# A change to a kernel

A Trainium2 kernel in Tile. Each change is traced through the code before it is run; then its result is given, and at the end why.

## The inputs

From the reference program:

~~~python
kernel_name = 'mk_adaln_d2_jaxref_r8_28c836'
~~~

The reference program's inputs, by name, type and shape:

~~~text
L0_attn_x: float32 [8, 256, 128]
L0_attn_w_qkv: float32 [384, 128]
L0_attn_w_gated: float32 [128, 128]
L0_attn_w_proj: float32 [128, 128]
L0_attn_gn_weight: float32 [128]
L0_attn_gn_bias: float32 [128]
L0_ffn_Wg: float32 [128, 8]
L0_ffn_W1: float32 [8, 128, 512]
L0_ffn_b1: float32 [8, 512]
L0_ffn_W2: float32 [8, 512, 128]
L0_ffn_b2: float32 [8, 128]
L0_c: float32 [8, 128]
L0_wmod: float32 [128, 768]
L1_attn_Wq: float32 [128, 128]
L1_attn_Wk: float32 [128, 128]
L1_attn_Wv: float32 [128, 128]
L1_attn_Wo: float32 [128, 128]
L1_ffn_router_w: float32 [8, 128]
L1_ffn_router_b: float32 [8]
L1_ffn_gate_w: float32 [8, 512, 128]
L1_ffn_up_w: float32 [8, 512, 128]
L1_ffn_down_w: float32 [8, 128, 512]
L1_c: float32 [8, 128]
L1_wmod: float32 [128, 768]
~~~

## The kernel

This version passes the check below. Parts that the changes do not touch are left out, as marked.

~~~python
from contextlib import ExitStack
import numpy as np
import concourse.bass as bass
import concourse.tile as tile
from concourse import mybir
from concourse.masks import make_causal_mask, make_identity
from concourse._compat import with_exitstack
FP = mybir.dt.float32
BF = mybir.dt.bfloat16
I32 = mybir.dt.int32
U32 = mybir.dt.uint32
AF = mybir.ActivationFunctionType
ALU = mybir.AluOpType
AX = mybir.AxisListType
P = 128
B, T, C = 8, 256, 128
NH, HD = 16, 8
NE, FF = 8, 512
NFC = FF // P
G = 4
GT = B * T // G
# ... lines 22 to 28 stand in the diff
EPS = 1e-5
SA, CA, SB, CB = range(4)
MOD_ORDER = (0, 1, 3, 4, 2, 5)
PACE = {
    "a0.kt": 3, "a0.rstd": 3, "a0.xn": 2, "a1.hT": 2, "a1.k": 2, "a1.q": 3, "a1.rstd": 2,
    "a1.stats": 0, "a1.turn": 2, "a1.xn": 0, "att.sums": 2, "att.weights": 0, "blanks": 2,
    "c0.begin": 2, "c0.gw": 3, "c1.begin": 8, "c1.gather": 2, "c1.out": 3, "c1.scale": 2,
    "cl.begin": 4, "cl.pp": 0, "e1.behind": 2, "head10": 0, "head13": 2, "head3": 0, "head9": 0,
    "mod.rows": 2, "n.pp": 0, "n.q": 2, "n.rstd": 2, "op.first": 4, "op.max": 3, "op.place": 0,
    "op.project": 0, "r0.count": 0, "r0.hot": 0, "r0.logits": 0, "r0.rstd": 4, "r0.top": 0,
    "r0.xn": 0, "r1.count": 0, "r1.logits": 0, "r1.rstd": 4, "ret.scores": 2, "ret.sums": 2,
}
@with_exitstack
def kernel_body(
    ctx: ExitStack,
    tc: tile.TileContext,
    x_in: bass.AP,
    l0_w: bass.AP,
    l0_gn: bass.AP,
    l0_wg: bass.AP,
    l0_ew: bass.AP,
    l0_b2: bass.AP,
    l0_c: bass.AP,
    l0_wmod: bass.AP,
    l1_w: bass.AP,
    l1_wr: bass.AP,
    l1_br: bass.AP,
    l1_ew: bass.AP,
    l1_c: bass.AP,
    l1_wmod: bass.AP,
    rope: bass.AP,
    headcols: bass.AP,
    headdiag: bass.AP,
    headpairs: bass.AP,
    out: bass.AP,
):
    nc = tc.nc
    const = ctx.enter_context(tc.tile_pool(name="const", bufs=1))
    ew = ctx.enter_context(tc.tile_pool(name="ew", bufs=6))
    wk = ctx.enter_context(tc.tile_pool(name="wk", bufs=2))
    sm = ctx.enter_context(tc.tile_pool(name="sm", bufs=3))
    ps = ctx.enter_context(tc.tile_pool(name="ps", bufs=2, space=bass.MemoryType.PSUM))
    def load(name, src, tag=None):
        t = const.tile(list(src.shape), FP, tag=tag or name, name=name)
# ... lines 73 to 77 left out
    xg.append(load("x0", x_view[0]))
# ... lines 79 to 82 left out
    for g in range(1, G):
        xg.append(load(f"x{g}", x_view[g]))
    cols_sb = load("cols", headcols)
    diag_sb = load("diag", headdiag)
    pairs_sb = load("pairs", headpairs)
    gn_sb = load("gn", l0_gn)
    wg_sb = load("wg", l0_wg)
    b2_sb = load("b2", l0_b2)
    c1_sb = load("c1", l1_c)
    wmod1_sb = load("wmod1", l1_wmod, "wmod")
    w1a_sb = load("w1a", l1_w)
# ... lines 94 to 103 stand in the diff
    nc.vector.tensor_copy(ident16, ident)
    cmask = const.tile([P, P], BF, tag="cmask", name="cmask")
    make_causal_mask(nc, cmask, mask_val=-1e30)
    tri = const.tile([P, P], FP, tag="tri", name="tri")
    nc.gpsimd.memset(tri, 1.0)
    nc.gpsimd.affine_select(
        out=tri, in_=tri, compare_op=ALU.is_ge, fill=0.0, base=0,
        pattern=[[1, P]], channel_multiplier=-1,
    )
    mhalf = const.tile([P, NTL], FP, tag="mhalf", name="mhalf")
    nc.gpsimd.memset(mhalf, -0.5)
    iota = const.tile([P, NE], FP, tag="iota", name="iota")
    nc.gpsimd.iota(iota, pattern=[[1, NE]], base=0, channel_multiplier=0,
# ... lines 117 to 129 stand in the diff
        vtiles.append(vzt)
        vz.append(vzt[:, : 4 * P].rearrange("p (j c) -> p j c", j=4))
        vd.append(
            vzt.rearrange("p (j x) -> p j x", x=P + HD)[:, :, :P]
            .rearrange("p j (i m) -> p j i m", i=4)[:, :, :, :HD]
        )
    ones16 = const.tile([P, P], BF, tag="ones16", name="ones16")
    zmax, tag_no = [], [0]
    for u in range(2):
        zmax.append(const.tile([P, 4, 4, 32], BF, tag=f"zmax{u}", name=f"zmax{u}"))
    def bank(tag, name):
        return ps.tile([P, 512], FP, tag=tag, name=name, bufs=NSC if tag == "sc" else 8 - NSC)
    sides = []
    def tick():
        for side in list(sides):
            if next(side, True):
                sides.remove(side)
    def hop(step):
        for _ in range(PACE.get(step, 1)):
            yield
    def ticks(step):
        for _ in range(PACE.get(step, 1)):
            tick()
    def settle():
        while sides:
            tick()
    def blanks():
# ... lines 157 to 159 left out
        nc.gpsimd.memset(ones16, 1.0)
        nc.gpsimd.memset(before16, 1.0)
        nc.gpsimd.affine_select(
            out=before16, in_=before16, compare_op=ALU.is_gt, fill=0.0, base=0,
            pattern=[[1, P]], channel_multiplier=-1,
        )
        nc.gpsimd.memset(upto, 1.0)
        nc.gpsimd.affine_select(
# ... lines 168 to 186 stand in the diff
    made = {}
    def modulation(layer, c_sb, wmod_sb):
        sc = const.tile([P, B], FP, tag=f"sc{layer}", name=f"sc{layer}")
        nc.scalar.activation(sc, c_sb, AF.Silu)
        yield from hop("mod.silu")
        pm = bank("sc", f"pmod{layer}")
        pmv = pm[:, : 4 * B].rearrange("p (s b) -> p s b", s=4)
        for s in range(4):
            nc.tensor.matmul(pmv[:, s, :], lhsT=wmod_sb[:, s, :], rhs=sc, start=True, stop=True)
        mod = const.tile([P, 4, B], FP, tag=f"mod{layer}", name=f"mod{layer}")
        nc.vector.tensor_copy(mod, pmv)
        for s in (CA, CB):
            nc.vector.tensor_scalar(mod[:, s, :], mod[:, s, :], 1.0, None, ALU.add)
        gates = const.tile([P, B, 2, P], FP, tag=f"gates{layer}", name=f"gates{layer}")
        rows = const.tile([P, B, 2, P], FP, tag="rows", name=f"rows{layer}")
        made[layer] = (mod, gates, rows)
        for b in range(0, B, 2):
            yield from hop("mod.next")
            if b % 4 == 0:
                scb = wk.tile([P, 4, P], FP, tag="hm", name=f"scb{layer}_{b}")
                nc.vector.tensor_copy(scb, sc[:, b : b + 4].unsqueeze(2).to_broadcast([P, 4, P]))
                yield from hop("mod.scb")
            pg = bank("sc", f"pg{layer}_{b}")
            for n in range(2):
                nc.tensor.matmul(
                    pg[:, n * 256 : (n + 1) * 256], lhsT=scb[:, b % 4 + n, :],
                    rhs=wmod_sb[:, 4:6, :], start=True, stop=True,
                )
            sign = wk.tile([P, 512], FP, tag="t1", name=f"sign{layer}_{b}")
            nc.vector.tensor_scalar(sign, pg, 0.0, 0.5, ALU.is_ge, ALU.subtract)
            size = wk.tile([P, 512], FP, tag="t2", name=f"size{layer}_{b}")
            nc.scalar.activation(size, pg, AF.Abs, scale=2.0)
            nc.vector.scalar_tensor_tensor(
                gates[:, b : b + 2].rearrange("p b s c -> p (b s c)"),
                size, 0.5, sign, ALU.max, ALU.mult,
            )
            yield from hop("mod.rows")
            pr = bank("sc", f"pr{layer}_{b}")
            for n in range(2):
                nc.tensor.matmul(
                    pr[:, n * 256 : (n + 1) * 256], lhsT=scb[:, b % 4 + n, :],
                    rhs=wmod_sb[:, 2:4, :], start=True, stop=True,
                )
            prv = pr.rearrange("p (b s c) -> p b s c", b=2, s=2)
            nc.scalar.copy(rows[:, b : b + 2, 0, :], prv[:, :, 0, :])
            nc.scalar.activation(rows[:, b : b + 2, 1, :], prv[:, :, 1, :], AF.Identity, bias=1.0)
    def transposed(key, tiles):
        pt = bank("sc", f"pt_{key}")
        for t, src in enumerate(tiles):
            nc.tensor.transpose(pt[:, t * P : (t + 1) * P], src, ident)
        return pt
    def inv_std(key, var, n):
        ve = sm.tile([P, n], FP, tag=f"ve{n}", name=f"ve_{key}")
        nc.vector.tensor_scalar(ve, var, EPS, None, ALU.add)
        rstd = sm.tile([P, n], FP, tag=f"rstd{n}", name=f"rstd_{key}")
        nc.gpsimd.tensor_tensor(rstd, ve, mhalf[:, :n], ALU.pow)
        return rstd
    def modulated_norm(key, g, layer, shift, scale, got, hm=None):
        st = sm.tile([P, NTL, 6], FP, tag="lnst", name=f"lnst_{key}", bufs=2)
        mv = sm.tile([P, NTL, 2], FP, tag="lnmv", name=f"lnmv_{key}")
# ... lines 247 to 254 left out
        for n in range(2):
            for t in (2 * n, 2 * n + 1):
                nc.vector.tensor_scalar(
                    xn[:, t, :], xg[g][:, t, :], mv[:, t, 0:1], rstd[:, t : t + 1],
                    ALU.subtract, ALU.mult,
                )
            if hm is not None:
                b, rows = 2 * g + n, made[layer][2]
                part = hm[:, 2 * n : 2 * n + 2, :]
                sc, sh = (rows[:, b, i, :].unsqueeze(1).to_broadcast([P, 2, P]) for i in (1, 0))
                nc.gpsimd.tensor_tensor(part, xn[:, 2 * n : 2 * n + 2, :], sc, ALU.mult)
                nc.gpsimd.tensor_tensor(part, part, sh, ALU.add)
# ... lines 267 to 269 left out
        hT = wk.tile([P, GT], FP, tag="hT", name=f"hT_{key}", bufs=3)
# ... lines 271 to 277 left out
        got.append(hT)
        yield from hop(f"{key[:2]}.hT")
    def by_channel(name, w, hT):
        p = bank("sc", name)
        nc.tensor.matmul(p, lhsT=w, rhs=hT, start=True, stop=True)
        return p
    def by_token(name, hT, w):
        p = bank("sc", name)
# ... lines 286 to 291 left out
    def add_gated(key, g, gates, which, y, tmp=None, add=nc.gpsimd):
        if tmp is None:
            tmp = wk.tile([P, NTL, P], FP, tag="t3", name=f"res_{key}", bufs=1)
        for n in range(2):
            gt = gates[:, 2 * g + n, which, :].unsqueeze(1).to_broadcast([P, 2, P])
            nc.vector.tensor_tensor(
                tmp[:, 2 * n : 2 * n + 2, :], y[:, 2 * n : 2 * n + 2, :], gt, ALU.mult
            )
        add.tensor_tensor(xg[g], xg[g], tmp, ALU.add)
    def masked(name, src):
        nc.gpsimd.affine_select(
            out=src, in_=src, compare_op=ALU.is_ge, fill=0.0, base=0,
            pattern=[[0, 4], [1, P]], channel_multiplier=-1,
        )
    def placed(name, tag, src):
        z = wk.tile([P, 4, T], FP, tag=tag, name=name)
        for j in range(4):
            col = cols_sb[:, 0, j : j + 1]
            if j % 2 == 0:
                nc.scalar.activation(z[:, j, :], src, AF.Copy, scale=col)
            else:
                nc.gpsimd.tensor_scalar(z[:, j, :], src, col, 1.0, ALU.mult, ALU.mult)
        return z
# ... lines 315 to 321 stand in the diff
        both = sm.tile([P, HT + 1, NE], BF, tag="both", name=f"both_{key}", bufs=2)
        nc.gpsimd.memset(both[:, HT, :], 0.0)
        lg = sm.tile(sh, FP, tag="lg", name=f"lg_{key}", bufs=2)
        mx = sm.tile(sh, FP, tag="mx", name=f"mx_{key}", bufs=2)
        mi = sm.tile(sh, U32, tag="mi", name=f"mi_{key}", bufs=2)
        for u in range(HG):
            g = HG * half + u
            while g not in ready:
# ... lines 330 to 332 left out
            hm = wk.tile([P, NTL, P], FP, tag="hm", name=f"hm_{key}_{u}")
            yield from modulated_norm(f"{key}_{u}", g, layer, SB, CB, got, hm)
            (hT,) = got
            p = bank("sc", f"plg_{key}_{u}")
            pv = p[:, : NTL * NE].rearrange("p (t e) -> p t e", t=NTL)
            for t in range(NTL):
                nc.tensor.matmul(
                    pv[:, t, :], lhsT=hT[:, t * P : (t + 1) * P], rhs=wr, start=True, stop=True
# ... lines 341 to 347 stand in the diff
            else:
                nc.vector.tensor_tensor(
                    lg[:, tiles, :], pv, bias.unsqueeze(1).to_broadcast([P, NTL, NE]), ALU.add
                )
            for t in range(u * NTL, (u + 1) * NTL):
                nc.vector.max(mx[:, t, :], lg[:, t, :])
                nc.vector.max_index(mi[:, t, :], mx[:, t, :], lg[:, t, :])
            yield from hop(f"r{layer}.top")
        at = sm.tile([P, 2, HT], FP, tag="at", name=f"at_{key}", bufs=2)
        nc.vector.tensor_copy(at, mi[:, :, 0:2].rearrange("p t k -> p k t"))
        pick = wk.tile([P, 2, HT, NE], FP, tag="pick", name=f"pick_{key}")
        for k in range(2):
            nc.vector.tensor_tensor(
                pick[:, k], iota.unsqueeze(1).to_broadcast(sh),
                at[:, k, :].unsqueeze(2).to_broadcast(sh), ALU.is_equal,
            )
        nc.vector.tensor_tensor(both[:, :HT, :], pick[:, 0], pick[:, 1], ALU.add)
        w = sm.tile([P, 4, HT], FP, tag="w2", name=f"w2_{key}")
        d, e = w[:, 2, :], w[:, 3, :]
        nc.vector.tensor_tensor(d, mx[:, :, 1], mx[:, :, 0], ALU.subtract)
        yield from hop(f"r{layer}.both")
        nc.scalar.activation(e, d, AF.Exp)
        pc = bank("sc", f"pc_{key}")[:, : (HT + 1) * NE].rearrange("p (t e) -> p t e", e=NE)
        nc.tensor.matmul(pc, lhsT=before16, rhs=both, start=True, stop=False, skip_group_check=True)
        for t in range(HT):
            nc.tensor.matmul(
                pc[:, t + 1 :, :], lhsT=ones16,
                rhs=both[:, t, :].unsqueeze(1).to_broadcast([P, HT - t, NE]),
                start=False, stop=(t == HT - 1), skip_group_check=True,
            )
        yield from hop(f"r{layer}.count")
        nc.vector.tensor_scalar(d, e, 1.0, None, ALU.add)
        nc.vector.reciprocal(w[:, 0, :], d)
# ... lines 381 to 389 stand in the diff
        nc.vector.tensor_tensor(big, upto, need.unsqueeze(1).to_broadcast([P, NE, NE]), ALU.mult)
        ends = sm.tile([P, NE], FP, tag="ends", name=f"ends_{key}", bufs=2)
# ... lines 392 to 403 stand in the diff
        )
        slot_f = sm.tile([P, 2, HT], FP, tag="slf", name=f"slf_{key}", bufs=2)
        nc.vector.tensor_reduce(slot_f, mine, AX.X, ALU.add)
        slot = sm.tile([P, 2, HT], I32, tag="slot", name=f"slot_{key}")
        nc.vector.tensor_copy(slot, slot_f)
        row = sm.tile([P, 2, HT], I32, tag="row", name=f"row_{key}", bufs=2)
        nc.vector.tensor_tensor(row, slot, low_bits, ALU.bitwise_and)
        part = sm.tile([P, 2, 2, HT], FP, tag="part", name=f"part_{key}")
        nc.vector.tensor_copy(part[:, 1], row)
# ... lines 413 to 435 stand in the diff
        for t in range(HT + 2):
            if t < HT:
                for k in range(2):
                    hot = sm.tile([P, P], BF, tag="hot", name=f"hot_{key}_{k}_{t}", bufs=4)
                    nc.vector.tensor_scalar(
                        hot, row16, part[:, 1, k, t : t + 1], None, ALU.is_equal
# ... lines 442 to 448 stand in the diff
                        pown, lhsT=hots[2 * (t - 2) + k], rhs=owner[:, :, k, t - 2, :],
                        start=(t == 2 and k == 0), stop=(t == HT + 1 and k == 1),
# ... lines 451 to 552 stand in the diff
        yield from hop(f"c{layer}.begin")
        gates = made[layer][1]
        if layer == 0:
            gw = wk.tile([P, 2, HT, NE], FP, tag="mine", name=f"gw_{key}", bufs=1)
            for k in range(2):
                nc.vector.tensor_tensor(
                    gw[:, k], pick[:, k], w[:, k, :].unsqueeze(2).to_broadcast([P, HT, NE]),
                    ALU.mult,
                )
            nc.vector.tensor_tensor(gw[:, 0], gw[:, 0], gw[:, 1], ALU.add)
            yield from hop("c0.gw")
        yks, accs = {}, []
        for at in range(HT + 2):
            u, t = divmod(at, NTL)
            if at < HT:
                if t == 0:
                    accs.append(wk.tile([P, NTL, P], FP, tag="y0", name=f"acc_{key}_{u}"))
                yk = wk.tile([P, 2, P], FP, tag="yk", name=f"yk_{key}_{at}", bufs=4)
# ... lines 571 to 577 stand in the diff
                    )
                    if k == 0:
                        yield from hop(f"c{layer}.gather")
            if at >= 2:
                u, t = divmod(at - 2, NTL)
                if layer == 0 and t == NTL - 2:
                    pw = bank("sc", f"pw_{key}_{u}")
                    for j in range(NTL):
                        nc.tensor.transpose(
                            pw[:NE, j * P : (j + 1) * P], gw[:, 0, u * NTL + j, :], ident
                        )
                    gwT = wk.tile([P, GT], FP, tag="t3", name=f"gwT_{key}_{u}", bufs=1)[:NE, :]
                    nc.scalar.copy(gwT, pw[:NE, :])
                yk, acc = yks[at - 2], accs[u]
                nc.scalar.activation(
                    acc[:, t, :], yk[:, 0, :], AF.Copy, scale=w[:, 0, at - 2 : at - 1]
# ... lines 594 to 597 left out
            nc.vector.scalar_tensor_tensor(
                acc[:, t, :], yk[:, 1, :], w[:, 1, at - 2 : at - 1], acc[:, t, :],
                ALU.mult, ALU.add,
# ... lines 601 to 603 left out
            g = HG * half + u
            if layer == 0:
                pb = by_token(f"pb_{key}_{u}", gwT, b2_sb)
                yield from hop("c0.b2")
                nc.vector.tensor_tensor(acc, acc, pb, ALU.add)
            add_gated(f"{key}_{u}", g, gates, 1, acc, acc, add)
# ... lines 610 to 613 left out
    def rotated(name, w, ws, hT, tab):
        t1 = wk.tile([P, 2, T], FP, tag="t1", name=f"{name}_1")
        t2 = wk.tile([P, 2, T], FP, tag="t2", name=f"{name}_2")
        for dst, wt, i in ((t1, w, tab), (t2, ws, tab + 1)):
            p = by_channel(f"p{name}{i}", wt, hT).rearrange("p (b t) -> p b t", b=2)
            nc.vector.tensor_tensor(
                dst, p, rope_sb[:, i, :].unsqueeze(1).to_broadcast([P, 2, T]), ALU.mult
            )
        r = wk.tile([P, GT], FP, tag=name[0] + "r", name=name)
        nc.gpsimd.tensor_tensor(r.rearrange("p (b t) -> p b t", b=2), t1, t2, ALU.add)
        return r
    def retention(groups, finished):
        grp, row = {}, {}
        rows = [(g, n) for g in groups for n in range(2)]
        def project(g):
# ... lines 629 to 639 left out
            S = wk.tile([P, 2, P], FP, tag="S", name=f"S_{key}")
            grp[g] = (hT, qr, kr, v, S, y)
            yield from hop("a0.v")
            pk = bank("sc", f"pk_{key}")
# ... lines 644 to 648 left out
            pS = bank("sc", f"pS_{key}")
# ... lines 650 to 654 left out
            nc.vector.tensor_tensor(
                S, pS[:, : 2 * P].rearrange("p (b c) -> p b c", b=2),
                diag_sb[:, 0, :].unsqueeze(1).to_broadcast([P, 2, P]), ALU.mult,
# ... lines 658 to 663 left out
        def scores(at, c):
# ... lines 665 to 668 left out
            for i in range(4):
                part = slice(32 * i, 32 * i + 32)
                sc = bank("sc", f"rs_{g}_{n}_{c}_{i}").rearrange("p (j t) -> p j t", j=4)
                nc.tensor.matmul(
                    sc, lhsT=kr[part, t0 : t0 + P], rhs=z[part, :, c * P : (c + 1) * P],
                    start=True, stop=True,
                )
                scs.append(sc)
            for i in range(4):
                a = wk.tile([P, 4, P], FP, tag="a", name=f"a_{g}_{n}_{c}_{i}", bufs=8)
                if i % 2 == 0:
                    nc.vector.tensor_tensor(
                        a, scs[i], tri.unsqueeze(1).to_broadcast([P, 4, P]), ALU.mult
# ... lines 682 to 685 left out
                as_.append(a)
            return as_
        def sums(at, c, as_):
            g, n = rows[at]
            qr, S, y = grp[g][1], grp[g][4], grp[g][5]
            py = bank("y", f"pr_{g}_{n}_{c}")[:, :P]
            if c == 1:
                t0 = n * T + P
                nc.tensor.matmul(
                    py, lhsT=S[:, n, :], rhs=qr[:, t0 : t0 + P], start=True, stop=False,
                    skip_group_check=True,
                )
            for j in range(4):
                for i in range(4):
                    part = slice(32 * i, 32 * i + 32)
                    nc.tensor.matmul(
                        py[part, :], lhsT=vz[2 * n + c][:, j, part], rhs=as_[i][:, j, :],
                        start=(c == 0 and j == 0), stop=(j == 3), skip_group_check=True,
                    )
            nc.scalar.copy(y[:, n, c * P : (c + 1) * P], py)
# ... lines 706 to 708 left out
        def normed(g, n):
# ... lines 710 to 712 left out
            if n == 0:
                gn[g] = (
                    sm.tile([P, 2, 6], FP, tag="gnst", name=f"gnst_{key}", bufs=2),
                    sm.tile([P, 2, 2], FP, tag="gnmv", name=f"gnmv_{key}"),
# ... lines 717 to 759 left out
        for step, _ in enumerate(project(groups[0])):
# ... lines 761 to 763 left out
        for at, (g, n) in enumerate(rows):
# ... lines 765 to 780 left out
    def hidden0(tag, we, xT):
        h = wk.tile([P, NFC, P], FP, tag="hs", name=f"h_{tag}", bufs=3)
        for half in range(2):
# ... lines 784 to 798 left out
    class Attention:
# ... lines 800 to 847 left out
        def maxima(self, at, c, k):
# ... lines 849 to 853 left out
            for i in range(4):
                sc = bank("sc", f"sm_{tag}_{i}").rearrange("p (j s) -> p j s", j=4)
                if k == c:
                    nc.tensor.matmul(
                        sc, lhsT=ident16, rhs=cmask.unsqueeze(1).to_broadcast([P, 4, P]),
# ... lines 859 to 862 left out
            for i in range(4):
                part = slice(32 * i, 32 * i + 32)
# ... lines 865 to 876 left out
            if k == c:
# ... lines 878 to 881 left out
                rest = sm.tile([P, 4, 4], FP, tag="nrest", name=f"nr_{tag}", bufs=2)
# ... lines 883 to 889 left out
                pt = ps.tile([P, 4, P], BF, tag="sc", name=f"pz_{g}_{n}_{c}", bufs=NSC)
# ... lines 891 to 898 left out
        def weights(self, at, c, k):
# ... lines 900 to 903 left out
            for i in range(4):
                part = slice(32 * i, 32 * i + 32)
                sc = bank("sc", f"se_{tag}_{i}").rearrange("p (j t) -> p j t", j=4)
                nc.tensor.matmul(sc, lhsT=ones16[part, :], rhs=m[part, :, :], start=True, stop=False)
                scs.append(sc)
            s0 = n * T + k * P
            for i in range(4):
                part = slice(32 * i, 32 * i + 32)
                nc.tensor.matmul(
                    scs[i], lhsT=kp[part, s0 : s0 + P], rhs=qz[part, :, c * P : (c + 1) * P],
                    start=False, stop=True,
                )
            for i in range(4):
# ... lines 917 to 920 left out
                es.append(e)
            return es
        def sums(self, at, c, k, es):
            g, n = self.rows[at]
            row = self.row[at]
            if k == 0:
                row["yd"] = bank("y", f"yd_{g}_{n}_{c}")[:, : 2 * P].rearrange(
# ... lines 928 to 940 left out
            if k == c:
                ys_sb = wk.tile([P, 2, P], FP, tag="ydc", name=f"ydc_{g}_{n}_{c}")
                nc.scalar.copy(ys_sb, yd)
                sides.append(self.close(g, n, c, ys_sb))
        def close(self, g, n, c, ys_sb):
            yield from hop("cl.begin")
            pn = bank("sc", f"pn_{g}_{n}_{c}")[:, : 2 * P].rearrange("p (i t) -> p i t", i=2)
# ... lines 948 to 957 left out
            nc.vector.tensor_tensor(self.grp[g][3][:, t0 : t0 + P], pn[:, 0, :], rs, ALU.mult)
# ... lines 959 to 964 left out
        def opening(self):
            self.empty_v()
            for at in (0, 1):
                g, n = self.rows[at]
                if n == 0:
                    yield from self.project(g)
                yield from hop("op.project")
                self.place_k(at)
                yield from hop("op.place")
                if at == 0:
                    yield from hop("op.first")
                    for c, k in ROUNDS:
                        self.maxima(0, c, k)
                        yield from hop("op.max")
                        self.max_rows()
                    self.place_q(0)
            yield from self.project(self.rows[2][0])
        def run(self):
            last = None
            rows = self.rows
            for at in range(len(rows)):
                nxt, prep = at + 1, at + 2
                if prep + 1 < len(rows) and rows[prep + 1][1] == 0:
                    sides.append(self.project(rows[prep + 1][0]))
                for r, (c, k) in enumerate(ROUNDS):
# ... lines 990 to 1005 left out
    def hidden1(tag, we, xT):
        pg = bank("sc", f"pg_{tag}").rearrange("p (f t) -> p f t", f=NFC)
        pu = bank("sc", f"pu_{tag}").rearrange("p (f t) -> p f t", f=NFC)
        for i, p in enumerate((pg, pu)):
            for fc in range(NFC):
                nc.tensor.matmul(
                    p[:, fc, :], lhsT=we[:, i * FF + fc * P : i * FF + (fc + 1) * P], rhs=xT,
# ... lines 1013 to 1015 left out
        nc.scalar.activation(sg, pg, AF.Silu)
        h = wk.tile([P, NFC, P], FP, tag="hs", name=f"h_{tag}", bufs=3)
        nc.vector.tensor_tensor(h, pu, sg, ALU.mult)
        return h
    with tc.manual_schedule():
        sides.append(modulation(0, c0_sb, wmod0_sb))
        sides.append(blanks())
        kept, mixed, attended = set(), set(), set()
# ... lines 1024 to 1041 stand in the diff
            sides.append(routing(half, 1, attended, wr_sb, br_sb))
        attn.run()
        while 1 not in begin:
# ... lines 1045 to 1053 stand in the diff
    f = np.float32
    p = np.arange(P)
    head, dim = p // HD, p % HD
    half = (dim // 2 * 2).astype(f)
    t = np.arange(T, dtype=f)
    inv_freq = (f(1.0) / f(10000.0) ** (half / f(HD))).astype(f)
    angle = (inv_freq[:, None] * t[None, :]).astype(np.float64)
    cos, sin = np.cos(angle), np.sin(angle)
    base = ((half + f(0.4) * f(HD)) / f(1.4 * HD)).astype(np.float64)
    power = (np.arange(T) - T // 2) / 512.0
    scale = base[:, None] ** power[None, :]
# ... lines 1065 to 1069 left out
    rope = np.stack([cos * fq, sign * sin * fq, cos * fk, sign * sin * fk], axis=1).astype(f)
    place = (head[:, None] % 4 == np.arange(4)[None, :]).astype(np.float64)
    cols = np.stack([place, place * HD**-0.5], axis=1).astype(f)
    same = (head[:, None] == head[None, :]).astype(np.float64)
    diag = np.stack([same, same / HD], axis=1).astype(f)
    pairs = np.zeros((P, 2, 2, P))
    for c in range(P):
        at = 32 * (c // 32) + 16 * (c // HD % 2)
# ... lines 1078 to 1080 left out
def _laid_out(i):
    a = {k: np.asarray(v) for k, v in i.items()}
    pairs = np.arange(C) ^ 1
    wq, wk, wv = np.split(a["L0_attn_w_qkv"], 3, axis=0)
    l0_w = [wq.T, wq[pairs].T, wk.T, wk[pairs].T, wv.T, a["L0_attn_w_gated"].T, a["L0_attn_w_proj"].T]
    l1_w = [a[f"L1_attn_{n}"].T for n in ("Wq", "Wk", "Wv", "Wo")]
    def mods(w):
        return w.reshape(C, 6, C)[:, list(MOD_ORDER), :]
    return {
        "x_in": a["L0_attn_x"].reshape(B * T, C),
        "l0_w": np.stack(l0_w, axis=1),
        "l0_gn": np.stack([a["L0_attn_gn_weight"], a["L0_attn_gn_bias"]], axis=1),
        "l0_wg": a["L0_ffn_Wg"],
        "l0_ew": np.concatenate(
            [
                a["L0_ffn_W1"],
                a["L0_ffn_b1"].reshape(NE, NFC, P).transpose(0, 2, 1),
                a["L0_ffn_W2"].reshape(NE, NFC, P, C).transpose(0, 2, 1, 3).reshape(NE, P, FF),
            ],
            axis=2,
# ... lines 1101 to 1104 left out
        "l1_w": np.stack(l1_w, axis=1),
        "l1_wr": a["L1_ffn_router_w"].T,
        "l1_br": a["L1_ffn_router_b"],
        "l1_ew": np.concatenate(
            [
                a["L1_ffn_gate_w"].transpose(0, 2, 1),
                a["L1_ffn_up_w"].transpose(0, 2, 1),
                a["L1_ffn_down_w"].reshape(NE, C, NFC, P).transpose(0, 3, 2, 1).reshape(NE, P, FF),
            ],
            axis=2,
# ... lines 1115 to 1119 left out
def kernel(**inputs):
# ... lines 1121 to 1124 left out
    for name, a in _laid_out(inputs).items():
        a = np.ascontiguousarray(a)
        arrays[f"in_{name}_dram"] = a
        args.append(
            nc.dram_tensor(
# ... lines 1130 to 1132 left out
    args.append(nc.dram_tensor("out_0_dram", (B * T, C), FP, kind="ExternalOutput").ap())
# ... lines 1134 to 1136 left out
    return r.results[0]["out_0_dram"].reshape(B, T, C)
~~~

## The check

Each version is built for the chip and then run in the instruction-level simulator with its race detector on. The run must end, and the outputs must be finite and agree with the reference within bounds. A version can fail by a data race, a semaphore race, a deadlock, NaN or inf, wrong values, a read of memory that it has not written, or a refusal by the build. The simulator fills memory that was never written with NaN and refuses most reads of bytes that still belong to an earlier tile. Tile gives a tile its slot at its first write; tiles of one tag take their slots in the order in which the code first writes them, while other ready work may be reordered; a deadlock over slots is found when the kernel is built.

## Change 1, to the kernel above

~~~diff
--- before.py
+++ after.py
@@ -22,7 +22,14 @@
 NTL = GT // P
 HG = 2
 HT = HG * NTL
+NB = (2 * G * NTL * P + NE * (P - 1)) // P
+EARLY = -(-(2 * HT * P - NE * (P - 1)) // P)
 NS = (2 * HT * P + NE * (P - 1)) // P
+LATE = NB - EARLY
+CHUNKS = [(j, min(j + 3, EARLY)) for j in range(0, EARLY, 3)]
+CHUNKS += [(j, min(j + NTL, NS)) for j in range(EARLY, NS, NTL)]
+CHUNKS += [(j, min(j + NTL, NB)) for j in range(NS, NB, NTL)]
+CHUNK_OF = {j: q for q, (a, b) in enumerate(CHUNKS) for j in range(a, b)}
 W0 = 2 * FF + NFC
 AHEAD = 16
 NSC = 7
@@ -94,10 +101,8 @@
     wr_sb = load("wr", l1_wr)
     br_sb = const.tile([P, NE], FP, tag="br", name="br_sb")
     nc.sync.dma_start(out=br_sb, in_=l1_br.partition_broadcast(P))
-    xs, ys = [], []
-    for half in range(G // HG):
-        xs.append(tc.dram_tile([HT * P, C], FP, name=f"xs{half}"))
-        ys.append(tc.dram_tile([NS * P, C], FP, name=f"ys{half}"))
+    xs = tc.dram_tile([G * GT, C], FP, name="xs")
+    ys = tc.dram_tile([NB * P, C], FP, name="ys")
     ident = const.tile([P, P], FP, tag="ident", name="ident")
     make_identity(nc, ident)
     ident16 = const.tile([P, P], BF, tag="ident16", name="ident16")
@@ -117,13 +122,13 @@
                    allow_small_or_imprecise_dtypes=True)
     before16 = const.tile([P, P], BF, tag="before16", name="before16")
     upto = const.tile([P, NE, NE], FP, tag="upto", name="upto")
-    marks = const.tile([P, NE, HT], FP, tag="marks", name="marks")
+    marks = const.tile([P, 2, NE, HT], FP, tag="marks", name="marks")
     row16 = const.tile([P, P], BF, tag="row16", name="row16")
-    block = const.tile([P, NS], FP, tag="block", name="block")
+    block = const.tile([P, NB], FP, tag="block", name="block")
     token_row = const.tile([P, 1], FP, tag="token_row", name="token_row")
-    token_tile = const.tile([P, 2, HT], FP, tag="token_tile", name="token_tile")
+    token_tile = const.tile([P, 2, 2, HT], FP, tag="token_tile", name="token_tile")
     low_bits = const.tile([P, 2, HT], I32, tag="low_bits", name="low_bits")
-    slot_no = const.tile([P, NS, NE], FP, tag="slot_no", name="slot_no")
+    seven = const.tile([P, 1], I32, tag="seven", name="seven")
     vz, vd, vtiles = [], [], []
     for t in range(NTL):
         vzt = const.tile([P, 4 * (P + HD)], FP, tag=f"vz{t}", name=f"vz{t}")
@@ -168,19 +173,20 @@
             out=upto, in_=upto, compare_op=ALU.is_ge, fill=0.0, base=0,
             pattern=[[1, NE], [-1, NE]], channel_multiplier=0,
         )
-        nc.gpsimd.iota(marks, pattern=[[0, NE], [P, HT]], base=0, channel_multiplier=0,
-                       allow_small_or_imprecise_dtypes=True)
+        for half in range(2):
+            nc.gpsimd.iota(marks[:, half], pattern=[[0, NE], [P, HT]], base=P - 1 + half,
+                           channel_multiplier=0, allow_small_or_imprecise_dtypes=True)
         nc.gpsimd.iota(row16, pattern=[[1, P]], base=0, channel_multiplier=0,
                        allow_small_or_imprecise_dtypes=True)
-        nc.gpsimd.iota(block, pattern=[[1, NS]], base=0, channel_multiplier=0,
+        nc.gpsimd.iota(block, pattern=[[1, NB]], base=0, channel_multiplier=0,
                        allow_small_or_imprecise_dtypes=True)
         nc.gpsimd.iota(token_row, pattern=[[0, 1]], base=0, channel_multiplier=1,
                        allow_small_or_imprecise_dtypes=True)
-        nc.gpsimd.iota(token_tile, pattern=[[0, 2], [1, HT]], base=0, channel_multiplier=0,
-                       allow_small_or_imprecise_dtypes=True)
+        for half in range(2):
+            nc.gpsimd.iota(token_tile[:, half], pattern=[[0, 2], [1, HT]], base=half * HT,
+                           channel_multiplier=0, allow_small_or_imprecise_dtypes=True)
         nc.gpsimd.iota(low_bits, pattern=[[0, 2], [0, HT]], base=P - 1, channel_multiplier=0)
-        nc.gpsimd.iota(slot_no, pattern=[[1, NS], [0, NE]], base=0, channel_multiplier=0,
-                       allow_small_or_imprecise_dtypes=True)
+        nc.gpsimd.iota(seven, pattern=[[0, 1]], base=NE - 1, channel_multiplier=0)
         yield from hop("blanks")
         for z in zmax:
             nc.gpsimd.memset(z, 0.0)
@@ -315,7 +321,7 @@
     def place_v(v, n):
         for t in (2 * n, 2 * n + 1):
             nc.gpsimd.tensor_copy(vd[t], v[:, t, :].rearrange("p (i j e) -> p j i e", i=4, j=4))
-    routed = {}
+    routed, halfway = {}, {}
     def route(layer, half, ready, wr, bias):
         key = f"r{layer}_{half}"
         sh = [P, HT, NE]
@@ -341,7 +347,7 @@
                 )
             yield from hop(f"r{layer}.logits")
             nc.scalar.dma_start(
-                out=xs[half].rearrange("(u t p) c -> u p t c", p=P, t=NTL)[u], in_=hm
+                out=xs.rearrange("(g t p) c -> g p t c", p=P, t=NTL)[g], in_=hm
             )
             if bias is None:
                 nc.vector.tensor_copy(lg[:, tiles, :], pv)
@@ -381,9 +387,24 @@
         nc.vector.tensor_tensor(w[:, 1, :], e, w[:, 0, :], ALU.mult)
         pos = sm.tile([P, HT + 1, NE], FP, tag="pos", name=f"pos_{key}", bufs=2)
         nc.vector.tensor_copy(pos, pc)
+        if half == 0:
+            left = sm.tile([P, NE], FP, tag="left", name=f"left_{key}", bufs=1)
+            base2 = sm.tile([P, NE], FP, tag="base2", name=f"base2_{key}", bufs=1)
+            past = sm.tile([P, 3, NE], FP, tag="past", name=f"past_{key}", bufs=1)
+            known = sm.tile([P, NS], FP, tag="known", name=f"known_{key}", bufs=1)
+            halfway[layer] = (left, base2, past, known)
+        else:
+            while layer not in halfway:
+                yield
+            left, base2, past, known = halfway[layer]
         big = sm.tile([P, NE, NE], FP, tag="big", name=f"big_{key}", bufs=2)
+        count = pos[:, HT, :]
+        if half == 1:
+            total = sm.tile([P, NE], FP, tag="total", name=f"total_{key}", bufs=1)
+            nc.vector.tensor_tensor(total, count, left, ALU.add)
+            count = total
         nc.vector.tensor_tensor(
-            big, pos[:, HT, :].unsqueeze(2).to_broadcast([P, NE, HT]), marks, ALU.is_gt
+            big, count.unsqueeze(2).to_broadcast([P, NE, HT]), marks[:, half], ALU.is_gt
         )
         need = sm.tile([P, NE], FP, tag="need", name=f"need_{key}", bufs=2)
         nc.vector.tensor_reduce(need, big, AX.X, ALU.add)
@@ -392,12 +413,38 @@
         nc.vector.tensor_reduce(ends, big, AX.X, ALU.add)
         first = sm.tile([P, NE], FP, tag="first", name=f"first_{key}", bufs=2)
         nc.vector.tensor_tensor(first, ends, need, ALU.subtract)
+        step = sm.tile([P, NE], FP, tag="step", name=f"step_{key}", bufs=2)
         yield from hop(f"r{layer}.ends")
         at_slot = sm.tile(sh, FP, tag="lg", name=f"as_{key}", bufs=2)
-        nc.vector.scalar_tensor_tensor(
-            at_slot, first.unsqueeze(1).to_broadcast(sh), float(P), pos[:, :HT, :],
-            ALU.mult, ALU.add,
-        )
+        over = sm.tile(sh, FP, tag="over", name=f"over_{key}", bufs=1)
+        if half == 0:
+            all_full = ends[:, NE - 1 : NE]
+            nc.vector.tensor_tensor(step, iota, ends, ALU.subtract)
+            nc.vector.tensor_scalar(step, step, all_full, float(P), ALU.add, ALU.mult)
+            nc.vector.scalar_tensor_tensor(
+                over, need.unsqueeze(1).to_broadcast(sh), float(P), pos[:, :HT, :],
+                ALU.mult, ALU.is_le,
+            )
+            nc.vector.tensor_tensor(
+                over, over, step.unsqueeze(1).to_broadcast(sh), ALU.mult
+            )
+            nc.vector.scalar_tensor_tensor(
+                at_slot, first.unsqueeze(1).to_broadcast(sh), float(P), pos[:, :HT, :],
+                ALU.mult, ALU.add,
+            )
+        else:
+            nc.vector.tensor_tensor(step, first, iota, ALU.subtract)
+            nc.vector.tensor_scalar(step, step, float(NE - 1), float(P), ALU.add, ALU.mult)
+            nc.vector.tensor_tensor(
+                over, pos[:, :HT, :], left.unsqueeze(1).to_broadcast(sh), ALU.add
+            )
+            nc.vector.scalar_tensor_tensor(
+                over, over, float(P), step.unsqueeze(1).to_broadcast(sh), ALU.is_ge, ALU.mult
+            )
+            nc.vector.tensor_tensor(
+                at_slot, pos[:, :HT, :], base2.unsqueeze(1).to_broadcast(sh), ALU.add
+            )
+        nc.vector.tensor_tensor(at_slot, at_slot, over, ALU.add)
         mine = wk.tile([P, 2, HT, NE], FP, tag="mine", name=f"mine_{key}", bufs=1)
         nc.vector.tensor_tensor(
             mine, pick, at_slot.unsqueeze(1).to_broadcast([P, 2, HT, NE]), ALU.mult
@@ -413,23 +460,32 @@
         nc.vector.tensor_tensor(part[:, 0], slot_f, part[:, 1], ALU.subtract)
         nc.vector.tensor_scalar(part[:, 0], part[:, 0], 1.0 / P, None, ALU.mult)
         yield from hop(f"r{layer}.part")
-        past = wk.tile([1, NS, NE], FP, tag="past", name=f"past_{key}", bufs=1)
+        ex = sm.tile([P, 1], I32, tag="ex", name=f"ex_{key}")
+        ex_f = sm.tile([P, 1], FP, tag="exf", name=f"exf_{key}", bufs=1)
+        behind = sm.tile([P, 3, NE], FP, tag="behind", name=f"behind_{key}", bufs=1)
+        if half == 0:
+            nc.vector.tensor_scalar(behind[:, 0, :], ends, token_row[:, 0:1], None, ALU.is_le)
+            nc.vector.tensor_reduce(ex_f, behind[:, 0, :], AX.X, ALU.add)
+            nc.vector.tensor_copy(ex, ex_f)
+        else:
+            nc.vector.tensor_tensor(past[:, 2, :], past[:, 2, :], ends, ALU.add)
+            nc.vector.tensor_scalar(behind, past, token_row[:, 0:1], None, ALU.is_le)
+            nc.vector.tensor_reduce(ex_f, behind, AX.XY, ALU.add)
+            nc.vector.tensor_scalar(ex, ex_f, float(3 * NE - 1), None, ALU.min)
+            nc.vector.tensor_tensor(ex, ex, seven, ALU.bitwise_and)
+        lo, n_blocks = ((0, NS), (EARLY, LATE))[half]
+        per = [P, 2, HT, n_blocks]
+        owner = wk.tile(
+            [P, 2, 2, HT, LATE], BF, tag="owner", name=f"owner_{key}", bufs=1
+        )[..., :n_blocks]
         nc.vector.tensor_tensor(
-            past, ends[0:1, :].unsqueeze(1).to_broadcast([1, NS, NE]), slot_no[0:1], ALU.is_le
-        )
-        ex_f = sm.tile([1, NS], FP, tag="exf", name=f"exf_{key}", bufs=1)
-        nc.vector.tensor_reduce(ex_f, past, AX.X, ALU.add)
-        ex = sm.tile([1, NS], I32, tag="ex", name=f"ex_{key}")
-        nc.vector.tensor_scalar(ex, ex_f, float(NE - 1), None, ALU.min)
-        per = [P, 2, HT, NS]
-        owner = wk.tile([P, 2, 2, HT, NS], BF, tag="owner", name=f"owner_{key}", bufs=1)
-        nc.vector.tensor_tensor(
-            owner[:, 1], block.unsqueeze(1).unsqueeze(1).to_broadcast(per),
+            owner[:, 1],
+            block[:, lo : lo + n_blocks].unsqueeze(1).unsqueeze(1).to_broadcast(per),
             part[:, 0].unsqueeze(3).to_broadcast(per), ALU.is_equal,
         )
         nc.vector.tensor_scalar(owner[:, 0], owner[:, 1], token_row[:, 0:1], None, ALU.mult)
         nc.vector.tensor_tensor(
-            owner[:, 1], owner[:, 1], token_tile.unsqueeze(3).to_broadcast(per), ALU.mult
+            owner[:, 1], owner[:, 1], token_tile[:, half].unsqueeze(3).to_broadcast(per), ALU.mult
         )
         yield from hop(f"r{layer}.owner")
         hots = []
@@ -442,7 +498,9 @@
                     )
                     hots.append(hot)
             if t == 2:
-                pown = bank("sc", f"pown_{key}")[:, : 2 * NS].rearrange("p (i j) -> p i j", i=2)
+                pown = bank("sc", f"pown_{key}")[:, : 2 * n_blocks].rearrange(
+                    "p (i j) -> p i j", i=2
+                )
             if t >= 2:
                 for k in range(2):
                     nc.tensor.matmul(
@@ -451,102 +509,129 @@
                     )
             if t % 2 == 1:
                 yield from hop(f"r{layer}.hot")
-        token = sm.tile([P, NS], I32, tag="token", name=f"token_{key}")
-        low = sm.tile([P, NS], FP, tag="low", name=f"low_{key}", bufs=1)
+        token = sm.tile([P, LATE], I32, tag="token", name=f"token_{key}")
+        low = sm.tile([P, LATE], FP, tag="low", name=f"low_{key}", bufs=1)[:, :n_blocks]
         nc.vector.tensor_copy(low, pown[:, 0, :])
-        nc.vector.scalar_tensor_tensor(token, pown[:, 1, :], float(P), low, ALU.mult, ALU.add)
+        if half == 0:
+            nc.vector.scalar_tensor_tensor(
+                known, pown[:, 1, :], float(P), low, ALU.mult, ALU.add
+            )
+            nc.vector.tensor_copy(token[:, :EARLY], known[:, :EARLY])
+            nc.vector.scalar_tensor_tensor(left, need, -float(P), pos[:, HT, :], ALU.mult, ALU.add)
+            nc.vector.tensor_scalar(base2, iota, all_full, float(P), ALU.add, ALU.mult)
+            nc.vector.tensor_tensor(base2, base2, left, ALU.add)
+            nc.vector.tensor_copy(past[:, 0, :], ends)
+            nc.vector.tensor_scalar(past[:, 1, :], iota, all_full, 1.0, ALU.add, ALU.add)
+            nc.vector.tensor_scalar(
+                past[:, 2, :], all_full.to_broadcast([P, NE]), float(NE), None, ALU.add
+            )
+        else:
+            n = NS - EARLY
+            nc.vector.tensor_tensor(low[:, :n], low[:, :n], known[:, EARLY:], ALU.add)
+            nc.vector.scalar_tensor_tensor(
+                token, pown[:, 1, :], float(P), low, ALU.mult, ALU.add
+            )
         yield from hop(f"r{layer}.token")
         routed[layer, half] = (slot, w, pick, ex, token)
     raw, begin, gathered = {}, set(), {}
-    def gather(layer, half, j):
-        q, t = j // NTL, j % NTL
+    def known_rows(layer, j):
+        return (layer, int(j >= EARLY)) in routed
+    def gather(layer):
+        j = gathered.get(layer, 0)
+        q = CHUNK_OF[j]
+        t = j - CHUNKS[q][0]
         if t == 0:
-            raw[layer, half, q] = wk.tile(
-                [P, NTL, P], FP, tag="xr", name=f"xr_{layer}_{half}_{q}", bufs=AHEAD // NTL
-            )
+            raw[layer, q] = wk.tile(
+                [P, NTL, P], FP, tag="xr", name=f"xr_{layer}_{q}", bufs=AHEAD // NTL
+            )
+        half = int(j >= EARLY)
         token = routed[layer, half][4]
-        gathered[layer, half] = j + 1
+        col = j - half * EARLY
+        gathered[layer] = j + 1
         nc.gpsimd.indirect_dma_start(
-            out=raw[layer, half, q][:, t, :], out_offset=None, in_=xs[half][:, :],
-            in_offset=bass.IndirectOffsetOnAxis(ap=token[:, j : j + 1], axis=0),
+            out=raw[layer, q][:, t, :], out_offset=None,
+            in_=xs[: HT * P, :] if half == 0 else xs[:, :],
+            in_offset=bass.IndirectOffsetOnAxis(ap=token[:, col : col + 1], axis=0),
         )
-    def begun(layer, half):
-        for j in range(2 * NTL):
-            gather(layer, half, j)
-            if j == NTL - 1:
+    def begun(layer):
+        for j in range(EARLY):
+            gather(layer)
+            if j == CHUNKS[0][1] - 1:
                 begin.add(layer)
             yield from hop("begun")
-    def experts(layer, half, blob, hidden, following=None):
-        ex = routed[layer, half][3]
-        ys_view = ys[half].rearrange("(j p) c -> p j c", p=P)
+    def experts(layer, blob, hidden, half_left):
+        ys_view = ys.rearrange("(j p) c -> p j c", p=P)
         def turn(q):
-            n = min(NTL, NS - q * NTL)
-            key = f"{layer}_{half}_{q}"
-            xr = raw[layer, half, q]
+            a, b = CHUNKS[q]
+            while gathered[layer] < b:
+                if known_rows(layer, gathered[layer]):
+                    gather(layer)
+                else:
+                    tick()
+            n = b - a
+            key = f"{layer}_{q}"
+            xr = raw[layer, q]
             pt = transposed(f"s{key}", [xr[:, t, :] for t in range(n)])
             xT = wk.tile([P, NTL, P], FP, tag="t2", name=f"xT_{key}")
             nc.scalar.copy(xT[:, :n, :].rearrange("p t c -> p (t c)"), pt[:, : n * P])
             return xT
         full = []
         def matrices(j):
+            ex = routed[layer, int(j >= EARLY)][3]
             src = blob[bass.ds(
-                nc.sync.value_load(ex[0:1, j : j + 1], min_val=0, max_val=NE - 1), 1
+                nc.sync.value_load(ex[j : j + 1, 0:1], min_val=0, max_val=NE - 1), 1
             ), :, :].rearrange("e p w -> p (e w)")
-            we = ew.tile([P, W0], FP, tag="ew", name=f"we_{layer}_{half}_{j}")
+            we = ew.tile([P, W0], FP, tag="ew", name=f"we_{layer}_{j}")
             if layer == 0:
                 nc.sync.dma_start(out=we, in_=src)
                 return we, we[:, W0 - FF :]
             nc.sync.dma_start(out=we[:, : 2 * FF], in_=src[:, : 2 * FF])
-            wd = wk.tile([P, FF], FP, tag="a", name=f"wd_{layer}_{half}_{j}", bufs=8)
+            wd = wk.tile([P, FF], FP, tag="a", name=f"wd_{layer}_{j}", bufs=8)
             nc.sync.dma_start(out=wd, in_=src[:, 2 * FF :])
             return we, wd
         def leave(j, w2, h, yr):
-            py = bank("sc", f"py_{layer}_{half}_{j}")[:, :P]
+            py = bank("sc", f"py_{layer}_{j}")[:, :P]
             for fc in range(NFC):
                 nc.tensor.matmul(
                     py, lhsT=h[:, fc, :], rhs=w2[:, fc * C : (fc + 1) * C],
                     start=(fc == 0), stop=(fc == NFC - 1),
                 )
-            nc.vector.tensor_copy(yr[:, j % NTL, :], py)
-            if j % NTL == NTL - 1 or j == NS - 1:
-                full.append((j // NTL * NTL, j + 1, yr))
+            a, b = CHUNKS[CHUNK_OF[j]]
+            nc.vector.tensor_copy(yr[:, j - a, :], py)
+            if j == b - 1:
+                full.append((a, b, yr))
         def store():
-            for q, end, yr in full:
-                nc.scalar.dma_start(out=ys_view[:, q:end, :], in_=yr[:, : end - q, :])
+            for a, b, yr in full:
+                nc.scalar.dma_start(out=ys_view[:, a:b, :], in_=yr[:, : b - a, :])
+                if b == NS:
+                    half_left()
             full.clear()
         xT = {0: turn(0)}
         hiddens = []
-        ahead = [(layer, half, j) for j in range(gathered[layer, half], NS)]
-        if following:
-            ahead += [(*following, j) for j in range(AHEAD)]
         def onward(j):
-            if ahead and ahead[0][:2] in routed:
-                part, at = ahead[0][1:]
-                if at // NTL + (part - half) * -(-NS // NTL) < j // NTL + AHEAD // NTL:
-                    gather(*ahead.pop(0))
-        for j in range(NS):
-            q = j // NTL
+            b = gathered[layer]
+            if b < NB and known_rows(layer, b) and CHUNK_OF[b] < CHUNK_OF[j] + AHEAD // NTL:
+                gather(layer)
+        for j in range(NB):
+            q = CHUNK_OF[j]
+            a, b = CHUNKS[q]
             onward(j)
-            if j % NTL == 0:
-                yr = wk.tile([P, NTL, P], FP, tag="yr", name=f"yr_{layer}_{half}_{q}")
+            if j == a:
+                yr = wk.tile([P, NTL, P], FP, tag="yr", name=f"yr_{layer}_{q}")
             we, w2 = matrices(j)
-            h = hidden(f"{layer}_{half}_{j}", we, xT[q][:, j % NTL, :])
+            h = hidden(f"{layer}_{j}", we, xT[q][:, j - a, :])
             ticks(f"e{layer}.hidden")
             store()
             if len(hiddens) == PACE.get(f"e{layer}.behind", 1):
                 leave(*hiddens.pop(0))
             onward(j)
             ticks(f"e{layer}.leave")
-            if j % NTL == 2 and (q + 1) * NTL < NS:
+            if j == min(a + 2, b - 1) and q + 1 < len(CHUNKS):
                 xT[q + 1] = turn(q + 1)
             hiddens.append((j, w2, h, yr))
         for more in hiddens:
             leave(*more)
         store()
-        for more in ahead:
-            while following not in routed:
-                tick()
-            gather(*more)
     def combined(layer, half, finished, add=nc.gpsimd):
         key = f"c{layer}_{half}"
         slot, w, pick, _, _ = routed[layer, half]
@@ -571,7 +656,8 @@
                 yks[at] = yk
                 for k in range(2):
                     nc.gpsimd.indirect_dma_start(
-                        out=yk[:, k, :], out_offset=None, in_=ys[half][:, :],
+                        out=yk[:, k, :], out_offset=None,
+                        in_=ys[: NS * P, :] if half == 0 else ys[:, :],
                         in_offset=bass.IndirectOffsetOnAxis(
                             ap=slot[:, k, at : at + 1], axis=0
                         ),
@@ -1024,18 +1110,22 @@
         def routing(half, *rest):
             yield from route(rest[0], half, *rest[1:])
             if half == 0:
-                yield from begun(rest[0], half)
+                yield from begun(rest[0])
         for half in range(2):
             sides.append(routing(half, 0, kept, wg_sb, None))
         retention(range(G), kept.add)
         while 0 not in begin:
             tick()
-        experts(0, 0, l0_ew, hidden0, (0, 1))
-        sides.append(modulation(1, c1_sb, wmod1_sb))
+        def later_modulation():
+            while (0, 1) not in routed:
+                yield
+            yield from modulation(1, c1_sb, wmod1_sb)
+        sides.append(later_modulation())
         attn = Attention(range(G), mixed, attended.add)
-        sides.append(combined(0, 0, mixed.add))
-        sides.append(attn.opening())
-        experts(0, 1, l0_ew, hidden0)
+        def prepared():
+            sides.append(combined(0, 0, mixed.add))
+            sides.append(attn.opening())
+        experts(0, l0_ew, hidden0, prepared)
         settle()
         sides.append(combined(0, 1, mixed.add))
         for half in range(2):
@@ -1045,9 +1135,7 @@
             tick()
         def leaves(queue):
             return lambda g: queue.dma_start(out=out_view[g], in_=xg[g])
-        experts(1, 0, l1_ew, hidden1, (1, 1))
-        sides.append(combined(1, 0, leaves(nc.scalar)))
-        experts(1, 1, l1_ew, hidden1)
+        experts(1, l1_ew, hidden1, lambda: sides.append(combined(1, 0, leaves(nc.scalar))))
         sides.append(combined(1, 1, leaves(nc.sync), nc.vector))
         settle()
 def _constants():
~~~

### Trace

1. The diff, hunk by hunk.
 - Constants: NB = 5112//128 = 39, EARLY = ceil(1032/128) = 9, NS = 23, LATE = 30. CHUNKS are (0,3),(3,6),(6,9),(9,13),(13,17),(17,21),(21,23),(23,27),(27,31),(31,35),(35,39).
 - DRAM: one `xs` of 2048 rows and one `ys` of 4992 rows.
 - Const tiles: `marks` and `token_tile` gain a half axis, `block` has 39 columns, `seven` is new, `slot_no` goes. The iotas follow.
 - `route`: `xs` store by group; `left`, `base2`, `past`, `known` pass from half 0 to half 1; new `total`, `step`, `over`, `behind`; `ex` is [P,1]; `owner`, `pown`, `low`, `token` are resized.
 - `gather`, `begun`, `experts`: one run of 39 blocks per layer. `combined` reads `ys[: NS * P]` or all of it. The driver adds `later_modulation`, `prepared` and the callbacks.

2. Half 0 block count. `marks[:, 0]` = 127+128i, so `count > marks` counts floor(count/128), and i to 7 covers a count of 1024. With F the sum of these, F >= (2048-1016)/128, hence F >= 9 = EARLY, and F <= 16.

3. Half 0 slots. A rank below 128*need gets first*128+pos. Otherwise `step` = (e-ends+F)*128 is added, giving 128(F+e)+pos-128*need, a remainder block per expert. Does F+8 exceed NS? F = 15 ends at block 22. F = 16 leaves every remainder empty, so no half 0 slot reaches block 23. `ys[: NS * P, :]` bounds all slots.

4. Half 1 slots. `left` = count-128*need lies in 0..127. `marks[:, 1]` = 128+128i makes need = ceil(total/128)-1, at most 8 for total 1151. A rank q = pos+left below 128 goes to 128(F+e)+q. Otherwise (first-e+7)*128 is added: 128(F+8+first)+q-128. Blocks used total at most F+8+(31-F) = 39 = NB, with empty experts included.

5. Expert numbers. Half 0: partition p counts `ends <= p`; loads use j < 9 <= F, so the value is at most 7. Half 1: p < F gives its expert; F <= p < F+8 gives 8+(p-F); beyond that 16+count, capped at 23. `bitwise_and` with 7 on two int32 tiles gives the expert. `past[:, 2]` is F+8 plus the new `ends`, as needed.

6. `value_load(ex[j : j + 1, 0:1])` now starts at partition j instead of 0. Is that legal for the sync sequencer? The Trainium skill does not say how a register load treats the partition; it is a scalar read of one 4-byte element, aligned to its size. All 128 partitions of `ex` are written. This stays a small open risk.

7. Token numbers. Half 0 computes `known` over 23 columns and `token[:, :9]`; gather reads col = j < 9. Half 1 has n = 14: `low[:, :14] + known[:, 9:]`, both 14 wide. Rows of one remainder block are disjoint between halves (half 1 starts at `left`), so adding is exact. `token_tile` base 8 gives rows from 1024. Values to 127 and 15 are exact in bf16. Empty rows point at row 0, a written row. `known` starts at block 0 and `block[:, 9:39]` matches column j-9. `pown` needs 60 fp32, within a bank.

8. Does half 1 read `left` before its write? `halfway[layer]` is set when half 0 creates the tiles, several hops before the writes in the token part, so the `while` does not close it. What orders them is `while g not in ready`: half 1 needs groups 2 and 3, half 0 only 0 and 1, and groups are finished in row order. From there half 0 needs `both`, `ends`, `part`, `owner` and `token`, one tick each, after a short norm; four more rows of retention or attention lie between. The ticks inside those rows are left out, but half 0 also has the lead of its own norm of group 1. No print shows half 1 overtaking.

9. Could `begun` overrun? Each call uses the shared counter, so an unfinished `begun` running beside `onward` could push gather past 9 and look up `routed[layer, 1]` early. Half 0 needs roughly twenty ticks after group 1 in layer 0 and about thirty in layer 1, and rows 4 to 7 plus the end of retention or attention pass first. Their exact ticks are left out; likely closed, not proved.

10. Slots of `xr` (4): `CHUNK_OF[b] < CHUNK_OF[j] + 4` permits chunks q to q+3, exactly four. `turn(q)` gathers its own chunk and ticks if half 1 is not routed, so chunk 3 at j = 8 waits for routing. Only t < n is written and only n are transposed, so the two- and three-block chunks read nothing unwritten.

11. Slots of `t2` (2): can modulation's `size` need a slot while two xT are live? `turn` ticks before it creates xT[q+1], leaving xT[q] plus one free slot. After creation, the next reader `hidden(b-1)` comes before any tick. For three-block chunks min(a+2, b-1) is the last block itself; for (21,23) it is 22. `yr` is stored by `store()` before the next chunk's first `leave`.

12. Modulation 1 overwrites tag `rows`, read by route(0,1). `while (0, 1) not in routed` puts its writes after those reads. It needs under twenty ticks, and blocks 9 to 22 give 28.

13. DRAM order. Half 0 gathers read `xs[: HT * P]` (groups 0 and 1), disjoint from half 1's stores. `prepared` fires after the store of (21,23), so all rows of `ys[: NS * P]` are written before combined(0,0); stores of 23 on are disjoint. Tile's semaphores cover store to gather, which the Trainium skill's DMA page demands. combined(0,1) runs after all 39 blocks.

14. Single-buffer tags. `over`, `behind`, `exf`, `total` are written and consumed without a yield. `left`, `base2`, `past`, `known` of layer 1 are first written after layer 0's half 1 is routed. `ends`, `need`, `pos` have two slots, one per half. `gw` in tag `mine` starts after route(0,1) is over.

15. Operands. Scalars are [P,1] fp32 or immediates; each vector operation has at most one PSUM input; the reduce over XY leaves one value per partition. Space: about 1.5 KB leaves with `slot_no` and the old `past`, and about as much arrives.

16. Weighing: arithmetic, bounds, slots and DRAM order close. Remaining are the partition-j `value_load` and the tick margins of steps 8 and 9. The riskiest access is half 1's read of `left`, closed by `while g not in ready`. The forecast is that it passes.

Verdict before the run: it passes the check (chance of passing: 80 in 100).

### Result

The version passed the check.

## Why change 1 passed

A near version deadlocked:

~~~text
DeadlockException: Deadlock detected!
Tile rows1_1601 (needed by I-1708, InstTensorCopy from kernel.py::237) is waiting for a slot of tag 'rows' of pool 'const' (bufs=1); all of that tag's slots are held by rows0_189.
Tile we_0_8_1958 (needed by I-1959, InstDMACopy from kernel.py::586) is waiting for a slot of tag 'ew' of pool 'ew' (bufs=6); all of that tag's slots are held by we_0_2_1680, we_0_3_1726, we_0_4_1771, we_0_5_1816, we_0_6_1874, we_0_7_1915.
If the tiles on a line above must be live at the same time, raise bufs= for their tag or give some of them another tag.
  line 1218, in kernel: with tile.TileContext(nc) as tc:
~~~

From that version to this one:

~~~diff
--- before.py
+++ after.py
@@ -1117,5 +1117,9 @@
         while 0 not in begin:
             tick()
-        sides.append(modulation(1, c1_sb, wmod1_sb))
+        def later_modulation():
+            while (0, 1) not in routed:
+                yield
+            yield from modulation(1, c1_sb, wmod1_sb)
+        sides.append(later_modulation())
         attn = Attention(range(G), mixed, attended.add)
         def prepared():
~~~

The weak place is tag `rows`, one slot in `const`. `rows0` is read in `modulated_norm` by both routings of layer 0, and `modulation(1, ...)` writes `rows1` into the same slot. The kernel before the change appended modulation 1 only after `experts(0, 0, ..., (0, 1))`, whose tail ran `while following not in routed: tick()`. The change merges the expert calls and removes that tail. `while 0 not in begin` waits only for half 0's first three gathers.

The near version appended modulation 1 at that point. Its message has `rows1_1601`, needed by I-1708, waiting on `rows0_189`. I-1708 lies between `we_0_2` (1680) and `we_0_3` (1726), so the write was issued around block 2. The likely remaining readers are the Pool operations of `route` for half 1, dependent on work behind the blocked write. The full `ew` tag at `we_0_8` is likely a consequence, since its six slots have consumers behind the same stall.

Here `while (0, 1) not in routed: yield` holds back all of modulation 1 until half 1 has read `rows0`. `turn(3)`, called at j = 8, ticks until `known_rows` holds, so that condition is met before block 9. The rule, from the code and the message: with bufs=1 under `tc.manual_schedule()`, the next tile's first write must follow, in code order, the old tile's last read when that read depends on work behind the write.

On a chip. No chip run of this version is shown, and a pass in the simulator leaves that open.

The trace in hindsight. The forecast was right. Step 12 decided it: it names tag `rows` and quotes the line that orders the write, though step 16 ranks the read of `left` as riskier.

Step 8 is false for layer 1: "`both`, `ends`, `part`, `owner` and `token`, one tick each" omits `r1.hot`, absent from PACE, so one hop at t = 1, 3, 5, 7, 9, five more. The write of `left` also precedes the `token` hop. Step 4's "need = ceil(total/128)-1" gives -1 at total 0; the code gives 0, and the bound of 39 stands.

Steps 8 and 9 rested on left-out ticks; the pass settles both, and step 6's `value_load`, for the checker only.

To carry over. When merged loops remove a wait such as `while following not in routed`, list every bufs=1 tag it protected, and check that each next tile's first write still comes after the old tile's last read in code order.
